# A change to a kernel

A Trainium2 kernel in raw Bass for eight cores. Each change is traced through the code before it is run; then its result is given, and at the end why.

## The inputs

From the reference program:

~~~python
kernel_name = 'mk_prb_d1_jaxref_1024_8d1682'
def setup_inputs(seed: int = 0):
    np.random.seed(seed)
    _w = jnp.asarray
    def _L0_attn_setup():
        import jax, jax.numpy as jnp
        import numpy as np
        HEADS = 16
        DIM_HEAD = 64
        SCALE = 8.0
        NUM_NULL_KV = 2
        NON_CAUSAL_PREFIX = 64
        LN_EPS = 1e-05
        def _l2norm(t):
            n = jnp.sqrt(jnp.sum(t * t, axis=-1, keepdims=True))
            return t / jnp.maximum(n, 1e-12)
        def _layer_norm(x, gamma):
            mu = jnp.mean(x, axis=-1, keepdims=True)
            var = jnp.mean((x - mu) ** 2, axis=-1, keepdims=True)
            return (x - mu) * jax.lax.rsqrt(var + LN_EPS) * gamma
        key = jax.random.key(seed)
        ks = jax.random.split(key, 6)
        b, n, dim = (2, 2048, 1024)
        inner = HEADS * DIM_HEAD
        return {'x': jax.random.normal(ks[0], (b, n, dim), jnp.float32), 'gamma': jnp.ones((dim,), jnp.float32), 'Wq': jax.random.normal(ks[1], (dim, inner), jnp.float32) * dim ** (-0.5), 'Wkv': jax.random.normal(ks[2], (dim, 2 * DIM_HEAD), jnp.float32) * dim ** (-0.5), 'q_scale': jnp.ones((DIM_HEAD,), jnp.float32), 'k_scale': jnp.ones((DIM_HEAD,), jnp.float32), 'null_kv': jax.random.normal(ks[3], (2, NUM_NULL_KV, DIM_HEAD), jnp.float32), 'Wout': jax.random.normal(ks[4], (inner, dim), jnp.float32) * inner ** (-0.5)}
    _L0_attn_in = _L0_attn_setup()
    def _L0_ffn_setup():
        import jax, jax.numpy as jnp
        import numpy as np
        EPS = 1e-05
        def _quantize(W):
            gamma = jnp.mean(jnp.abs(W))
            return jnp.clip(jnp.round(W / (gamma + EPS)), -1.0, 1.0)
        key = jax.random.key(seed)
        k_x, k_w1, k_b1, k_w2, k_b2 = jax.random.split(key, 5)
        n_embd = 1024
        d_ff = 4 * n_embd
        B, S = (4, 4096)
        bound1 = 1.0 / np.sqrt(n_embd)
        bound2 = 1.0 / np.sqrt(d_ff)
        x = jax.random.normal(k_x, (B, S, n_embd), dtype=jnp.float32)
        W1 = jax.random.uniform(k_w1, (d_ff, n_embd), jnp.float32, -bound1, bound1)
        b1 = jax.random.uniform(k_b1, (d_ff,), jnp.float32, -bound1, bound1)
        W2 = jax.random.uniform(k_w2, (n_embd, d_ff), jnp.float32, -bound2, bound2)
        b2 = jax.random.uniform(k_b2, (n_embd,), jnp.float32, -bound2, bound2)
        return {'x': x, 'W1': W1, 'b1': b1, 'W2': W2, 'b2': b2}
    _L0_ffn_in = _L0_ffn_setup()
    _d = {
        "L0_attn_x": _L0_attn_in["x"],
        "L0_attn_gamma": _L0_attn_in["gamma"],
        "L0_attn_Wq": _L0_attn_in["Wq"],
        "L0_attn_Wkv": _L0_attn_in["Wkv"],
        "L0_attn_q_scale": _L0_attn_in["q_scale"],
        "L0_attn_k_scale": _L0_attn_in["k_scale"],
        "L0_attn_null_kv": _L0_attn_in["null_kv"],
        "L0_attn_Wout": _L0_attn_in["Wout"],
        "L0_ffn_W1": _L0_ffn_in["W1"],
        "L0_ffn_b1": _L0_ffn_in["b1"],
        "L0_ffn_W2": _L0_ffn_in["W2"],
        "L0_ffn_b2": _L0_ffn_in["b2"],
    }
    _x0 = _d["L0_attn_x"]
    _d["L0_attn_x"] = jax.random.normal(jax.random.fold_in(jax.random.key(seed), 1), (8, 2048, 1024), dtype=_x0.dtype)
    del _x0
    return _d
~~~

## The kernel

This version passes the check below. Parts that the changes do not touch are left out, as marked.

~~~python
import contextlib
import numpy as np
import ml_dtypes
import concourse.bass as bass
import concourse.mybir as mybir
from concourse.bass_utils import run_bass_kernel_spmd
F32 = mybir.dt.float32
BF16 = mybir.dt.bfloat16
FP8 = mybir.dt.float8e4
F32R = mybir.dt.float32r
AF = mybir.ActivationFunctionType
ALU = mybir.AluOpType
# ... lines 13 to 16 left out
SCALE = 8.0
T, D, H, F, PRE = 2048, 1024, 16, 4096, 64
NT, ND, NF, NB, NP, BW = 16, 8, 32, 4, 8, 512
NJ = 128
def make_consts():
    t = np.arange(128)[None, :]
    kk = np.arange(128)[:, None]
    m0 = kk <= t
    m1 = m0 | ((t < PRE) & (kk < PRE))
    blk = np.zeros((128, 128), np.float32)
# ... lines 27 to 38 stand in the diff
MASKN = {}
for _s, (_b, _p, _c) in enumerate(STEPS):
# ... lines 41 to 44 left out
for _s, (_b, _p, _c) in enumerate(STEPS):
    AVS[_s + (3 if _c == 0 else 2)].append(_s)
for _l in AVS:
    _l.sort()
# ... lines 49 to 147 stand in the diff
for _u in range(NW):
    _l = 8 + _u * 48 // 10
    for _k in range(4):
        put(3, _l + _k, "w", _u, 2 * _k, 2 * _k + 2)
# ... lines 152 to 192 stand in the diff
    else:
# ... lines 194 to 242 stand in the diff
    W2r = dW2T.rearrange("(c p) d -> c p d", p=128)
    stack = contextlib.ExitStack()
    def sem(name):
        return stack.enter_context(nc.semaphore(name))
    def sb(name, shape, dtype):
        return stack.enter_context(nc.sbuf_tensor(name, shape, dtype))
    pst = contextlib.ExitStack()
    ps = pst.enter_context(nc.psum_tensor("ps", [128, 4, 512], F32))
    pav = pst.enter_context(nc.psum_tensor("pav", [128, 2, 512], F32))
# ... lines 252 to 256 left out
    QO = sb("QO", [128, ND, T], BF16)
    Wqb = sb("Wqb", [128, ND, D], BF16)
    stg = sb("stg", [128, 4, D], F32)
    atmp = sb("atmp", [128, D], BF16)
# ... lines 261 to 275 stand in the diff
    nks = sb("nks", [128, 2], F32)
    cmax = sb("cmax", [128, 1], F32)
    negC = sb("negC", [128, 1], F32)
    epsc = sb("epsc", [128, 1], F32)
    tiny = sb("tiny", [128, 1], F32)
    mv = sb("mv", [128, NB, 4, 2], F32)
    lnv = sb("lnv", [128, NB, 4], F32)
# ... lines 283 to 290 stand in the diff
    thr = sb("thr", [128, 2], F32)
# ... lines 292 to 310 stand in the diff
    r2 = contextlib.ExitStack()
    W1q = r2.enter_context(nc.sbuf_tensor("W1q", [128, ND, F], FP8))
    W2q = r2.enter_context(nc.sbuf_tensor("W2q", [128, NF, D], FP8))
    r3 = contextlib.ExitStack()
    attnT = r3.enter_context(nc.sbuf_tensor("attnT", [128, 6, 2, BW], BF16))
    khsT = r3.enter_context(nc.sbuf_tensor("khsT", [128, T], BF16))
    sq = r3.enter_context(nc.sbuf_tensor("sq", [128, 512], F32R))
    rs = r3.enter_context(nc.sbuf_tensor("rs", [128, 512], F32))
    qf = r3.enter_context(nc.sbuf_tensor("qf", [128, 2, 512], F32))
# ... lines 320 to 322 left out
    r3pad = r3.enter_context(nc.sbuf_tensor("r3pad", [128, 8, 1024], BF16))
    xw = r3.enter_context(nc.sbuf_tensor("xw", [128, 4, 512], F32))
# ... lines 325 to 337 stand in the diff
    s_s8r = sem("s_s8r")
    s_cmax = sem("s_cmax")
    s_negC = sem("s_negC")
    s_nksq = sem("s_nksq")
    s_nkmm = sem("s_nkmm")
# ... lines 343 to 352 stand in the diff
    s_wgp = sem("s_wgp")
# ... lines 354 to 359 stand in the diff
    s_mv = sem("s_mv")
    s_lnv = sem("s_lnv")
# ... lines 362 to 365 left out
    s_um = sem("s_um")
    s_sqa = sem("s_sqa")
    s_sqp = sem("s_sqp")
    s_qf = sem("s_qf")
    s_ss = sem("s_ss")
    s_uln = sem("s_uln")
    s_urs = sem("s_urs")
    s_khs = sem("s_khs")
# ... lines 374 to 381 stand in the diff
    s_avs = sem("s_avs")
    s_av = sem("s_av")
# ... lines 384 to 390 left out
    s_gmm = sem("s_gmm")
# ... lines 392 to 406 left out
    def bank(key):
        if key in WBANK:
            return pw[:, WBANK[key], :]
        if key[0] == "cm":
            return pav[:, 0, 256 * key[1]:256 * key[1] + 256]
        if key[0] == "v":
            return pav[:, 1, :]
        return ps[:, 2, :] if key[0] == "q" else ps[:, 3, :]
    def wait_mul(eng, key):
        if key[0] == "k":
            eng.wait_ge(s_khs, key[1] + 1)
        else:
            eng.wait_ge(s_qmul, NP * key[1] + key[2] + 1)
    def work_wait(pe, key):
# ... lines 421 to 438 stand in the diff
            pe.wait_ge(s_thr, 2)
    ACCB = [pav[:, 0, :], pav[:, 1, :], pw[:, 0, :], pw[:, 1, :]]
    def tensor(pe):
# ... lines 442 to 446 left out
                pe.wait_ge(s_xnT[k], 16 * b)
        def stage(s):
# ... lines 449 to 456 stand in the diff
                if g == 1:
                    pe.wait_ge(s_cen, 2)
                pe.wait_ge(s_od, 16)
                for c in range(ND):
                    if g == 0 and c < 4:
# ... lines 462 to 468 stand in the diff
                k = s[1]
                pe.wait_ge(s_id, 16)
                pe.wait_ge(s_xn, k + 1)
# ... lines 472 to 487 stand in the diff
                    work_wait(pe, s[:2])
                    pe.wait_ge(s_wkv, 2)
                    tokens_ready(B)
                for c in range(c0, c1):
                    mm = pe.matmul(bank(s[:2]), Wkk[:, c, :], xnT[:, c, B * BW:(B + 1) * BW],
# ... lines 493 to 521 left out
            elif kind == "ss":
# ... lines 523 to 525 left out
                if key in SQA:
                    pe.wait_ge(s_sqa, SQA[key] + 1)
                else:
                    pe.wait_ge(s_sqp, SQP[key] + 1)
                pe.matmul(bank(s), blkr[:], sq[:], start=True,
                          stop=True).then_inc(s_ss, 1)
# ... lines 532 to 539 stand in the diff
                if c0 == 0:
                    work_wait(pe, s[:2])
                    pe.wait_ge(s_wout, 16)
                    pe.wait_ge(s_oT[i % 4], 16 * (i // 4 + 1))
                for c in range(c0, c1):
                    mm = pe.matmul(bank(s[:2]), QO[:, c, i * 128:(i + 1) * 128], Wqb[:, c, hh * 512:hh * 512 + 512],
                                   start=(c == 0), stop=(c == ND - 1))
                if c1 == ND:
                    mm.then_inc(s_w, 1)
        def scores(st):
            b, p, c = STEPS[st]
            j0 = max(0, c - 4 * b) * 128
            if c == 0:
                pe.wait_ge(s_qmul, NP * b + p + 1)
# ... lines 554 to 561 stand in the diff
        def values(st):
            b, p, c = STEPS[st]
            pr = b * NP + p
            r = max(0, c - 4 * b)
            if c == 0:
                pe.wait_ge(s_v, b + 1)
# ... lines 568 to 575 stand in the diff
                    pe.wait_ge(s_mask, MASKN[st])
                for hh in range(2):
                    mm = pe.matmul(pav[:, hh, qt * 65:qt * 65 + 65],
                                   attnT[:, st % 6, hh, qt * 128:(qt + 1) * 128], vones[:, c, :],
# ... lines 580 to 594 stand in the diff
        for sl in range(NS + LAG):
            if sl < NS:
# ... lines 597 to 602 left out
        for g in range(NB):
            for fc in range(NF):
# ... lines 605 to 612 left out
                mm.then_inc(s_mm1, 1)
            for jj in range(4):
                for hh in range(2):
                    i = g * 4 + jj
# ... lines 617 to 623 stand in the diff
                        pe.wait_ge(s_y, n - 3)
                    if n >= NW:
                        pe.wait_ge(s_oT[jj], 16 * NB)
# ... lines 627 to 629 left out
                    for fc in range(NF):
# ... lines 631 to 634 left out
                        mm = pe.matmul(ACCB[n % 4], h_sb[:, fc, jj * 128:(jj + 1) * 128],
                                       W2q[:, fc, hh * 512:hh * 512 + 512], start=(fc == 0 and n < NW),
                                       stop=(fc == NF - 1))
                    mm.then_inc(s_acc, 1)
# ... lines 639 to 665 stand in the diff
            slot = u % 4
            ve.wait_ge(s_stg[slot], 16 * (u // 4 + 1))
# ... lines 668 to 696 left out
        def stage(s):
# ... lines 698 to 710 left out
            elif kind == "ln3":
# ... lines 712 to 727 left out
                ve.tensor_scalar(xnbf[:, k, :], xr_sb[:, k, :], rstd[:, B, k:k + 1], nmr[:, B, k:k + 1], ALU.mult,
                                 ALU.add).then_inc(s_xn, 1)
# ... lines 730 to 747 stand in the diff
                ve.tensor_copy(vones[:, 4 * B:4 * B + 4, 0:64],
# ... lines 749 to 763 stand in the diff
                                            ALU.mult, ALU.mult).then_inc(s_khs, 1)
                else:
                    b, p = key[1], key[2]
                    ve.tensor_tensor(QO[:, p, b * BW:(b + 1) * BW], src, rs[:],
                                     ALU.mult).then_inc(s_qmul, 1)
# ... lines 769 to 779 left out
                ve.tensor_scalar(thr[:], bank(("g2",))[:, 0:2], 0.5 / (F * D), 0.5 * Q_EPS, ALU.mult,
                                 ALU.add).then_inc(s_thr, 1)
                ve.tensor_scalar(nthr[:], bank(("g2",))[:, 0:2], -0.5 / (F * D), -0.5 * Q_EPS, ALU.mult,
                                 ALU.add).then_inc(s_thr, 1)
# ... lines 784 to 807 left out
        for n in range(2 * NT):
            i, hh = divmod(n, 2)
# ... lines 810 to 812 left out
            ve.tensor_tensor(stg[:, i % 4, hh * 512:hh * 512 + 512], ACCB[n % 4],
# ... lines 814 to 824 stand in the diff
            if kind == "ln2":
                B = s[1]
                if B == 0:
                    k = s[2]
                    ac.wait_ge(s_mv, k + 1)
                    ac.activation(lnv[:, 0, k:k + 1], mv[:, 0, k, 1:2], AF.Ln, bias=epsc[:, 0:1]).then_inc(s_lnv, 1)
# ... lines 831 to 837 left out
            elif kind == "nk":
# ... lines 839 to 841 left out
                ac.activation(nkr[:], nkl[:], AF.Exp, scale=-0.5).then_inc(s_nkr, 1)
            elif kind == "xt":
                k = s[1]
                ac.wait_ge(s_xt, k + 1)
                ac.activation(xnT[:, :, k * 128:(k + 1) * 128], psb[:, k, :].rearrange("p (c t) -> p c t", c=ND),
# ... lines 847 to 883 stand in the diff
            ac.activation(attnT[:, st % 6, :, j0:512], ps[:, 2 * (st % 2):2 * (st % 2) + 2, 0:512 - j0], AF.Exp,
                          bias=negC[:, 0:1]).then_inc(s_exp, 1)
        for s in PREL:
            stage(s)
        ac.wait_ge(s_negC, 1)
# ... lines 889 to 895 left out
        for g in range(NB):
            for fc in range(NF):
# ... lines 898 to 904 left out
                if g == 0 and fc == 24:
                    for j in range(4):
                        ac.wait_ge(s_oT[j], 16 * NB)
                if g > 0 and fc == 0:
# ... lines 909 to 918 stand in the diff
        gp.tensor_copy(Wvb[:], wkv32[:, :, 64:128]).then_inc(s_wkv, 1)
        def stage(s):
            kind = s[0]
# ... lines 922 to 954 stand in the diff
            if st in MASKN:
                b, p, c = STEPS[st]
                j0 = (c - 4 * b) * 128
# ... lines 958 to 963 left out
        gp.dma_start(out=b2_sb[:], in_=db2.broadcast_to([128, D])).then_inc(s_b2, 16)
        gp.wait_ge(s_b2, 16)
        for i in range(NT):
            gp.wait_ge(s_xf[i % 4], 16 * (i // 4 + 1))
            gp.tensor_tensor(stg[:, i % 4, :], stg[:, i % 4, :], b2_sb[:], ALU.add).then_inc(s_xb, 1)
# ... lines 969 to 978 stand in the diff
            nload[0] += 1
            if u >= NJ:
                return
            if u >= 4:
                sy.wait_ge(s_wfree, u - 3)
# ... lines 984 to 986 left out
        def stage(s):
# ... lines 988 to 997 left out
            elif kind == "xld":
                B = s[1]
# ... lines 1000 to 1021 left out
        for sl in range(NS + LAG):
            for s in SCHED[sl]:
                stage(s)
            for st in AVS[sl]:
                pr = pair_end(st)
# ... lines 1027 to 1033 stand in the diff
                        sy.dma_start_transpose(QO[:, :, i * 128:(i + 1) * 128], o_sb[:, k, :]).then_inc(s_oT[k], 16)
        for _ in range(NJ - NJA):
            load()
        sy.wait_ge(s_wfree, NJ)
# ... lines 1038 to 1076 left out
def kernel(L0_attn_x, L0_attn_gamma, L0_attn_Wq, L0_attn_Wkv, L0_attn_q_scale,
           L0_attn_k_scale, L0_attn_null_kv, L0_attn_Wout, L0_ffn_W1, L0_ffn_b1,
           L0_ffn_W2, L0_ffn_b2):
    def arr(a):
        return np.ascontiguousarray(a, dtype=np.float32)
    x = arr(np.asarray(L0_attn_x))
# ... lines 1083 to 1109 stand in the diff
~~~

## The check

Each version is built for the chip and then run in the instruction-level simulator with its race detector on. The run must end, and the outputs must be finite and agree with the reference within bounds. A version can fail by a data race, a semaphore race, a deadlock, NaN or inf, wrong values, a read of memory that it has not written, or a refusal by the build. The simulator fills memory that was never written with NaN and refuses most reads of bytes that still belong to an earlier tile.

## Change 1, to the kernel above

~~~diff
--- before.py
+++ after.py
@@ -27,12 +27,9 @@
     blk[0:64, 0:64] = 1.0
     blk[64:128, 64:128] = 1.0
     return {
-        "c_mask": np.stack([m0, m1], 1).astype(ml_dtypes.bfloat16),
-        "c_ones_d": np.full((128, 128), 1.0 / D, ml_dtypes.bfloat16),
-        "c_ones_f": np.ones((128, 128), np.float32),
-        "c_blk": blk,
         "c_ident": np.eye(128).astype(ml_dtypes.bfloat16),
-    }
+        "c_od_mask": np.concatenate([np.full((128, 128), 1.0 / D), m0, m1], 1).astype(ml_dtypes.bfloat16),
+    }, blk
 STEPS = [(b, p, c) for b in range(NB) for p in range(NP) for c in range(4 * b + 4)]
 NS = len(STEPS)
 FIRST = [STEPS.index((b, 0, 0)) for b in range(NB)] + [NS]
@@ -49,99 +46,87 @@
 def pair_end(st):
     b, p, c = STEPS[st]
     return b * NP + p if c == 4 * b + 3 else None
-NGROUP = [[(0, 2), (2, 4), (4, 6), (6, 8)], [(0, 2), (2, 4), (4, 6), (6, 8)], [(0, 2), (2, 4), (4, 8)], [(0, 8)]]
-NULLS = [(b, g) for b in range(NB) for g in range(len(NGROUP[b]))]
-NIDX = {key: n for n, key in enumerate(NULLS)}
-NCUM = [sum(len(NGROUP[a]) for a in range(b + 1)) for b in range(NB)]
-def null_of(b, p):
-    for g, (p0, p1) in enumerate(NGROUP[b]):
-        if p0 <= p < p1:
-            return NIDX[b, g]
 PREL = [("ln1", 0, 0), ("ln2", 0, 0), ("ln1", 0, 1), ("ln2", 0, 1), ("ln3", 0, 0), ("xt", 0), ("ln1", 0, 2),
         ("ln2", 0, 2), ("ln3", 0, 1), ("xt", 1), ("ln1", 0, 3), ("ln2", 0, 3), ("ln3", 0, 2), ("xt", 2),
-        ("ln3", 0, 3), ("wga", 0), ("wga", 1), ("wgp", 0, 2), ("wga", 2), ("xt", 3), ("wga", 3), ("wgp", 0, 3),
-        ("s8",), ("nk",), ("k", 0, 0, 8), ("cm", 0), ("sq", ("k", 0)), ("cen", 0), ("ss", ("k", 0)), ("rs", ("k", 0)),
-        ("mul", ("k", 0)), ("q", 0, 0, 0, 8), ("sq", ("q", 0, 0)), ("cen", 1), ("v", 0, 0), ("v", 0, 1),
-        ("ss", ("q", 0, 0)), ("rs", ("q", 0, 0)), ("mul", ("q", 0, 0)), ("nulls",),
-        ("q", 0, 1, 0, 4), ("wgp", 1, 0), ("wgp", 1, 1), ("wgp", 1, 2), ("wgp", 1, 3), ("xld", 1)]
+        ("s8",), ("nk",), ("ln3", 0, 3), ("xt", 3), ("wga", 0), ("wga", 1), ("wgp", 0, 2), ("wga", 2), ("wga", 3),
+        ("wgp", 0, 3), ("k", 0, 0, 8), ("sq", ("k", 0)), ("cm", 0), ("cen", 0), ("ss", ("k", 0)), ("ln", ("k", 0)),
+        ("ex", ("k", 0)), ("q", 0, 0, 0, 8), ("sq", ("q", 0, 0)), ("mul", ("k", 0)), ("v", 0, 0), ("v", 0, 1),
+        ("ss", ("q", 0, 0)), ("ln", ("q", 0, 0)), ("ex", ("q", 0, 0)), ("cen", 1), ("mul", ("q", 0, 0)),
+        ("v", 0, 2), ("v", 0, 3), ("q", 0, 1, 0, 8), ("nulls",), ("vev", 0), ("qf", ("q", 0, 1)),
+        ("sq", ("q", 0, 1))]
+PREL += [("wgp", g, j) for g in (1, 2, 3) for j in range(4)] + [("xld", 1)]
 SCHED = [[] for _ in range(NS + LAG)]
+SLOT = {s: -1 for s in PREL}
 def put(b, l, *stage):
     SCHED[FIRST[b] + l].append(stage)
+    SLOT[stage] = FIRST[b] + l
+EARLY = [("k", 0), ("k", 1), ("q", 1, 0)] + [("q", 0, p) for p in range(NP)]
+DIRECT = [("k", 0), ("q", 0, 0)]
 def put_chunk(b, l, key, parts):
     for k in range(parts):
         put(b, l + k, *key, k * 8 // parts, (k + 1) * 8 // parts)
     l += parts
-    if key[1] > 0:
-        put(b, l - 1, "qf", key)
-        l += 1
-    put(b, l - 1, "sq", key)
-    put(b, l, "ss", key)
-    put(b, l, "rs", key)
-    put(b, l + 1, "mul", key)
+    put(b, l, "qf", key)
+    if key in EARLY:
+        put(b, l, "sq", key)
+        put(b, l + 2, "ss", key)
+        put(b, l + 2, "ln", key)
+        put(b, l + 3, "ex", key)
+        put(b, l + 4, "mul", key)
+    else:
+        put(b, l + 1, "sq", key)
+        put(b, l + 3, "ss", key)
+        put(b, l + 4, "ln", key)
+        put(b, l + 5, "ex", key)
+        put(b, l + 6, "mul", key)
 def put_values(b, l, B):
     for k in range(4):
         put(b, l + k // 2, "v", B, k)
     put(b, l + 2, "vev", B)
-def put_null(b, l, B, g):
-    put(b, l, "null", B, g)
-    put(b, l + 1, "nexp", B, g)
 def put_ln(b, l, B, d):
     for k in range(4):
         put(b, l + d * k, "ln1", B, k)
     put(b, l + 4 * d, "ln2", B)
     for k in range(4):
         put(b, l + 4 * d + 1 + d * k, "ln3", B, k)
-put(0, 0, "q", 0, 1, 4, 8)
-put(0, 0, "sq", ("q", 0, 1))
-put(0, 0, "v", 0, 2)
-put(0, 0, "v", 0, 3)
-put(0, 0, "vev", 0)
-put(0, 0, "cm", 1)
-put(0, 0, "cen", 2)
-put(0, 1, "ss", ("q", 0, 1))
-put(0, 1, "rs", ("q", 0, 1))
+put(0, 0, "ss", ("q", 0, 1))
+put(0, 0, "ln", ("q", 0, 1))
+put(0, 1, "ex", ("q", 0, 1))
 put(0, 2, "mul", ("q", 0, 1))
-put(0, 2, "cen", 3)
-put_null(0, 3, 0, 0)
-for _g in (2, 3):
-    for _k in range(4):
-        put(0, 1 + 8 * (_g - 2) + _k, "wgp", _g, _k)
-    put(0, 5 + 8 * (_g - 2), "cm", _g)
-    put(0, 6 + 8 * (_g - 2), "cen", 2 * _g)
-    put(0, 8 + 8 * (_g - 2), "cen", 2 * _g + 1)
-for _p in range(2, NP):
-    put_chunk(0, 4 * _p - 6, ("q", 0, _p), 2)
-    if _p % 2 == 1:
-        put_null(0, 4 * _p - 2, 0, _p // 2)
-put_ln(0, 3, 1, 1)
-put(0, 13, "xld", 2)
-put_values(0, 21, 1)
-put_chunk(0, 24, ("k", 1), 2)
-put_chunk(0, 27, ("q", 1, 0), 2)
-put_chunk(1, 0, ("q", 1, 1), 2)
-put_null(1, 4, 1, 0)
-for _p in range(2, NP):
-    put_chunk(1, 6 * _p - 7, ("q", 1, _p), 4)
-    if _p % 2 == 1:
-        put_null(1, 6 * _p - 1, 1, _p // 2)
+for _g, _l in ((1, -1), (2, 2), (3, 6)):
+    if _g == 1:
+        PREL += [("cm", 1), ("cmc", 1), ("cen", 2)]
+        put(0, 1, "cen", 3)
+    else:
+        put(0, _l, "cm", _g)
+        put(0, _l + 1, "cmc", _g)
+        put(0, _l + 2, "cen", 2 * _g)
+        put(0, _l + 4, "cen", 2 * _g + 1)
+for _p, _l in zip(range(2, NP), (0, 4, 8, 11, 14, 18)):
+    put_chunk(0, _l, ("q", 0, _p), 2)
+put_ln(0, 5, 1, 1)
+put(0, 15, "xld", 2)
+put_chunk(0, 21, ("k", 1), 2)
+put_chunk(0, 24, ("q", 1, 0), 2)
+put_chunk(0, 28, ("q", 1, 1), 2)
+put_values(0, 30, 1)
 put_ln(1, 2, 2, 3)
 put(1, 28, "xld", 3)
-put_values(1, 41, 2)
-put_chunk(1, 44, ("k", 2), 4)
-put_chunk(1, 50, ("q", 2, 0), 4)
-put_chunk(1, 56, ("q", 2, 1), 4)
-put_null(2, 0, 2, 0)
+for _p in range(2, NP):
+    put_chunk(1, 6 * _p - 10, ("q", 1, _p), 4)
+put_chunk(1, 38, ("k", 2), 4)
+put_chunk(1, 44, ("q", 2, 0), 4)
+put_chunk(1, 50, ("q", 2, 1), 4)
+put_values(1, 55, 2)
 put_ln(2, 2, 3, 3)
-for _p in range(2, NP):
-    put_chunk(2, 6 * _p - 11, ("q", 2, _p), 4)
-put_null(2, 14, 2, 1)
-put_null(2, 38, 2, 2)
+put_chunk(1, 57, ("q", 2, 2), 4)
+for _p in range(3, NP):
+    put_chunk(2, 6 * _p - 18, ("q", 2, _p), 4)
 for _p in range(NP):
-    put_chunk(2, 37 + 6 * _p, ("q", 3, _p), 4)
-put(2, 85, "wold")
-put_chunk(2, 85, ("k", 3), 4)
-put_values(2, 91, 3)
-put_null(2, 94, 3, 0)
+    put_chunk(2, 30 + 6 * _p, ("q", 3, _p), 4)
+put(2, 77, "wold")
+put_chunk(2, 78, ("k", 3), 4)
+put_values(2, 86, 3)
 NW = 24
 for _u in range(4):
     put(3, 0, "wx", _u)
@@ -152,41 +137,42 @@
     put(3, _l + 4, "wadd", _u)
     put(3, _l + 5, "wst", _u)
     if _u + 4 < NW:
-        put(3, _l + 9, "wx", _u + 4)
+        put(3, _l + 14, "wx", _u + 4)
 def jobs(b, pairs, locs):
     for p in pairs:
         for l in locs:
             put(b, p * (4 * b + 4) + l, "job")
-jobs(0, range(3, NP), (2,))
-jobs(0, range(5, NP), (3,))
-jobs(1, range(NP), (2, 3, 4, 5))
-jobs(2, range(4), (2, 3, 4, 6, 7, 8))
-put(2, 48, "g1")
-put(2, 49, "g2")
-put(2, 50, "g3")
-jobs(2, range(4, NP), (3, 5, 7, 9))
-jobs(3, range(NP), (2, 4, 7, 10, 12))
+jobs(0, range(4, NP), (2,))
+jobs(1, range(6), (2, 3, 4, 5))
+jobs(1, range(6, NP), (2, 4, 5))
+jobs(2, range(6), (2, 4, 6, 7, 9))
+put(2, 70, "g1")
+put(2, 71, "g2")
+put(2, 73, "g3")
+jobs(2, range(6, NP), (3, 5, 6, 8, 10))
+jobs(3, range(NP), (2, 5, 8, 11))
 ORDER = list(PREL)
 for _s in range(NS + LAG):
     ORDER += SCHED[_s]
-POS = {s: i for i, s in enumerate(ORDER) if s[0] != "job"}
 NJA = sum(1 for s in ORDER if s[0] == "job")
 assert 96 <= NJA <= NJ
 UNITS = [s[1] for s in ORDER if s[0] == "ss"]
 UIDX = {key: n for n, key in enumerate(UNITS)}
 NU = len(UNITS)
-assert [s[1] for s in ORDER if s[0] == "sq"] == [s[1] for s in ORDER if s[0] == "rs"] == UNITS
-assert [s[1] for s in ORDER if s[0] == "mul"] == UNITS
+for _k in ("sq", "ln", "ex", "mul"):
+    assert [s[1] for s in ORDER if s[0] == _k] == UNITS
 assert [s[:-2] for s in ORDER if s[0] in ("k", "q") and s[-1] == 8] == UNITS
-SQP = {key: n for n, key in enumerate(k for k in UNITS if k[1] > 0)}
-SQA = {key: n for n, key in enumerate(k for k in UNITS if k[1] == 0)}
+COPIES = [s[1] for s in ORDER if s[0] == "qf"]
+QF = {key: n for n, key in enumerate(COPIES)}
+SQA = {key: n for n, key in enumerate(k for k in UNITS if k in EARLY)}
+SQP = {key: n for n, key in enumerate(k for k in UNITS if k not in EARLY)}
 WGP = {s[1:]: n for n, s in enumerate(s for s in ORDER if s[0] == "wgp")}
 OWNB = {("cm", 0), ("cm", 1), ("v", 0), ("q", 0, 0), ("ss", ("q", 0, 0))}
-RELEASE = {"null": "nexp", "g2": "g3", "w": "wadd", "v": "vev"}
 WBANK, WPREV = {}, {}
 _last = [None, None]
+_free = [-9, -9]
 for _s in ORDER:
-    if _s[0] in ("null", "g2", "cm", "ss"):
+    if _s[0] in ("g2", "cm", "ss"):
         _key = _s
     elif _s[0] in ("k", "q", "w", "v"):
         _key = _s[:3] if _s[0] == "q" else _s[:2]
@@ -194,49 +180,37 @@
         continue
     if _key in WBANK or _key in OWNB:
         continue
-    def _free(i):
-        k = _last[i]
-        if k is None:
-            return -1
-        if k[0] in ("k", "q"):
-            return POS["mul" if k in SQA else "qf", k]
-        if k[0] == "ss":
-            return POS["rs", k[1]]
-        if k[0] == "cm":
-            return POS["cen", 2 * k[1] + 1]
-        return POS[(RELEASE[k[0]],) + k[1:]]
-    _i = min((0, 1), key=_free)
-    assert _free(_i) < POS[_s], (_key, _last)
+    _i = 0 if _free[0] <= _free[1] else 1
+    assert _free[_i] <= SLOT[_s], (_key, _last)
     WBANK[_key], WPREV[_key] = _i, _last[_i]
     _last[_i] = _key
+    if _key[0] in ("k", "q"):
+        _free[_i] = SLOT["mul" if _key in DIRECT else "qf", _key]
+    elif _key[0] == "ss":
+        _free[_i] = SLOT["ln", _key[1]]
+    else:
+        _free[_i] = SLOT[({"cm": "cmc", "g2": "g3", "w": "wadd", "v": "vev"}[_key[0]],) + _key[1:]]
 def build_program():
     nc = bass.Bass("TRN2", target_bir_lowering=False)
     def din(name, shape):
         return nc.dram_tensor(name, shape, F32, kind="ExternalInput").ap()
     dx = din("x", [T, D])
-    dgamma = din("gamma", [128, ND])
-    dWq = din("Wq", [D, D])
-    dWkv = din("Wkv", [D, 128])
-    dqs2 = din("q_scale", [128, 1])
-    dks2 = din("k_scale", [128, 1])
-    dqsr = din("q_scale_row", [1, 64])
-    dksr = din("k_scale_row", [1, 64])
-    dnk = din("null_k", [128, 2])
-    dvn = din("null_v", [32, H, 65])
+    dWq = din("Wq", [4, 128, ND, 256])
+    dWkv = din("Wkv", [128, ND, 128])
+    dcfr = din("c_fr", [128, 260])
+    dcfp = din("c_fp", [128, 168])
+    dvn = din("null_v", [128, 4, 65])
     dWout = din("Wout", [D, D])
     dW1T = din("W1T", [D, F])
-    db1 = din("b1", [128, NF])
     dW2T = din("W2T", [F, D])
     db2 = din("b2", [1, D])
     dY = nc.dram_tensor("y", [T, D], F32, kind="ExternalOutput").ap()
     dcon = {}
-    for n, a in make_consts().items():
+    for n, a in make_consts()[0].items():
         dt = BF16 if a.dtype == ml_dtypes.bfloat16 else F32
         dcon[n] = nc.dram_tensor(n, list(a.shape), dt, kind="ExternalInput").ap()
     xr = dx.rearrange("(i p) d -> i p d", p=128)
     yr = dY.rearrange("(i p) d -> i p d", p=128)
-    Wqr = dWq.rearrange("(c p) e -> p c e", p=128)
-    Wkvr = dWkv.rearrange("(c p) e -> p c e", p=128)
     Woutr = dWout.rearrange("(c p) e -> p c e", p=128)
     ypr = nc.dram_tensor("ypart", [T, D], F32).ap().rearrange("(i p) d -> i p d", p=128)
     W1r = dW1T.rearrange("(c p) (q f) -> q c p f", p=128, q=4)
@@ -261,15 +235,14 @@
     Wkk = sb("Wkk", [128, ND, 128], BF16)
     Wvb = sb("Wvb", [128, ND, 64], BF16)
     blkr = sb("blkr", [128, 128], F32R)
-    mask = sb("mask", [128, 2, 128], BF16)
-    ones_d = sb("ones_d", [128, 128], BF16)
-    ones_f = sb("ones_f", [128, 128], F32)
-    b1_sb = sb("b1_sb", [128, NF], F32)
-    gam = sb("gam", [128, ND], F32)
-    qs2 = sb("qs2", [128, 1], F32)
-    ks2 = sb("ks2", [128, 1], F32)
+    od_mask = sb("od_mask", [128, 384], BF16)
+    ones_d = od_mask[:, 0:128]
+    mask = od_mask[:, 128:384].rearrange("p (m t) -> p m t", m=2)
+    cfp = sb("cfp", [128, 168], F32)
+    gam = cfp[:, 0:ND]
+    b1_sb = cfp[:, ND:ND + NF]
+    ones_f = cfp[:, 40:168]
     s8col = sb("s8col", [128, 1], F32)
-    nk = sb("nk", [128, 2], F32)
     nksq = sb("nksq", [128, 2], F32)
     nkl = sb("nkl", [128, 2], F32)
     nkr = sb("nkr", [128, 2], F32)
@@ -283,8 +256,8 @@
     rstd = sb("rstd", [128, NB, 4], F32)
     nmr = sb("nmr", [128, NB, 4], F32)
     bst = sb("bst", [128, 4, 2, 6], F32)
-    nexpT = sb("nexpT", [128, 2, BW], BF16)
-    nkst = sb("nkst", [128, 288], BF16)
+    cms = sb("cms", [128, 256], F32)
+    nkz = sb("nkz", [128, 640], BF16)
     rec = sb("rec", [128, 2, 4], F32)
     pabs = sb("pabs", [128, 64], F32)
     gcol = sb("gcol", [128, 2], F32)
@@ -292,19 +265,22 @@
     nthr = sb("nthr", [128, 2], F32)
     r1 = contextlib.ExitStack()
     vones = r1.enter_context(nc.sbuf_tensor("vones", [128, NT, 65], BF16))
-    vn = r1.enter_context(nc.sbuf_tensor("vn", [128, H, 65], BF16))
+    vn = r1.enter_context(nc.sbuf_tensor("vn", [128, 4, 65], BF16))
     r1.close()
     r1 = contextlib.ExitStack()
     b2_sb = r1.enter_context(nc.sbuf_tensor("b2_sb", [128, D], F32))
-    r1pad = r1.enter_context(nc.sbuf_tensor("r1pad", [128, 32], BF16))
     r2 = contextlib.ExitStack()
     wq32 = r2.enter_context(nc.sbuf_tensor("wq32", [128, ND, D], F32))
     xr_sb = r2.enter_context(nc.sbuf_tensor("xr_sb", [128, 4, D], F32))
     xnbf = r2.enter_context(nc.sbuf_tensor("xnbf", [128, 4, D], BF16))
-    qsr = r2.enter_context(nc.sbuf_tensor("qsr", [128, 64], F32))
-    ksr = r2.enter_context(nc.sbuf_tensor("ksr", [128, 64], F32))
+    cfr = r2.enter_context(nc.sbuf_tensor("cfr", [128, 260], F32))
+    blk = cfr[:, 0:128]
+    qsr = cfr[:, 128:192]
+    ksr = cfr[:, 192:256]
+    qs2 = cfr[:, 256:257]
+    ks2 = cfr[:, 257:258]
+    nk = cfr[:, 258:260]
     s8r = r2.enter_context(nc.sbuf_tensor("s8r", [128, 64], F32))
-    blk = r2.enter_context(nc.sbuf_tensor("blk", [128, 128], F32))
     ident = r2.enter_context(nc.sbuf_tensor("ident", [128, 128], BF16))
     wkv32 = r2.enter_context(nc.sbuf_tensor("wkv32", [128, ND, 128], F32))
     r2.close()
@@ -325,13 +301,10 @@
     r3.close()
     r3 = contextlib.ExitStack()
     h_sb = r3.enter_context(nc.sbuf_tensor("h_sb", [128, NF, BW], BF16))
-    s_const = sem("s_const")
-    s_rows = sem("s_rows")
     s_wkvl = sem("s_wkvl")
     s_wkv = sem("s_wkv")
-    s_early = sem("s_early")
-    s_gam = sem("s_gam")
-    s_vnz = sem("s_vnz")
+    s_cfr = sem("s_cfr")
+    s_cfp = sem("s_cfp")
     s_vn = sem("s_vn")
     s_set = sem("s_set")
     s_s8 = sem("s_s8")
@@ -343,10 +316,9 @@
     s_nkl = sem("s_nkl")
     s_nkr = sem("s_nkr")
     s_nks = sem("s_nks")
-    s_nkst = sem("s_nkst")
+    s_nkz = sem("s_nkz")
     s_id = sem("s_id")
     s_od = sem("s_od")
-    s_blk = sem("s_blk")
     s_blkr = sem("s_blkr")
     s_wq = [sem(f"s_wq{g}") for g in range(4)]
     s_wga = sem("s_wga")
@@ -354,6 +326,7 @@
     s_xt = sem("s_xt")
     s_xe = sem("s_xe")
     s_cm = sem("s_cm")
+    s_cmc = sem("s_cmc")
     s_cen = sem("s_cen")
     s_x = [sem(f"s_x{k}") for k in range(4)]
     s_bn = sem("s_bn")
@@ -374,8 +347,6 @@
     s_qmul = sem("s_qmul")
     s_vmm = sem("s_vmm")
     s_v = sem("s_v")
-    s_nsc = sem("s_nsc")
-    s_nexp = sem("s_nexp")
     s_score = sem("s_score")
     s_exp = sem("s_exp")
     s_mask = sem("s_mask")
@@ -421,18 +392,16 @@
         last = WPREV.get(key)
         if last is None:
             return
-        if last[0] == "null":
-            pe.wait_ge(s_nexp, NIDX[last[1:]] + 1)
-        elif last in SQP:
-            pe.wait_ge(s_qf, SQP[last] + 1)
-        elif last in SQA:
+        if last in QF:
+            pe.wait_ge(s_qf, QF[last] + 1)
+        elif last[0] in ("k", "q"):
             wait_mul(pe, last)
         elif last[0] == "ss":
             pe.wait_ge(s_uln, UIDX[last[1]] + 1)
         elif last[0] == "v":
             pe.wait_ge(s_v, last[1] + 1)
         elif last[0] == "cm":
-            pe.wait_ge(s_cen, 2 * last[1] + 2)
+            pe.wait_ge(s_cmc, last[1])
         elif last[0] == "w":
             pe.wait_ge(s_wadd, last[1] + 1)
         else:
@@ -449,8 +418,8 @@
             kind = s[0]
             if kind == "nk":
                 pe.wait_ge(s_nksq, 1)
-                pe.wait_ge(s_blk, 16)
-                pe.matmul(pav[:, 1, 508:510], blk[:], nksq[:], start=True, stop=True).then_inc(s_nkmm, 1)
+                pe.wait_ge(s_cfr, 16)
+                pe.matmul(pav[:, 1, 508:510], blk, nksq[:], start=True, stop=True).then_inc(s_nkmm, 1)
             elif kind == "cm":
                 g = s[1]
                 work_wait(pe, s)
@@ -462,7 +431,7 @@
                         pe.wait_ge(s_wga, c + 1)
                     elif c % 2 == 0:
                         pe.wait_ge(s_wgp, WGP[g, c // 2] + 1)
-                    mm = pe.matmul(bank(s)[:, 0:256], ones_d[:], Wqb[:, c, g * 256:g * 256 + 256],
+                    mm = pe.matmul(bank(s)[:, 0:256], ones_d, Wqb[:, c, g * 256:g * 256 + 256],
                                    start=(c == 0), stop=(c == ND - 1))
                 mm.then_inc(s_cm, 1)
             elif kind == "xt":
@@ -472,16 +441,6 @@
                 for c in range(ND):
                     tr = pe.transpose(psb[:, k, c * 128:(c + 1) * 128], xnbf[:, k, c * 128:(c + 1) * 128], ident[:])
                 tr.then_inc(s_xt, 1)
-            elif kind == "null":
-                b, g = s[1], s[2]
-                p0, p1 = NGROUP[b][g]
-                work_wait(pe, s)
-                pe.wait_ge(s_nkst, 2)
-                pe.wait_ge(s_qmul, NP * b + p1)
-                for p in range(p0, p1):
-                    mm = pe.matmul(bank(s)[0:32, :], nkst[:, 32 * p:32 * p + 32], QO[:, p, b * BW:(b + 1) * BW],
-                                   start=(p == p0), stop=(p == p1 - 1))
-                mm.then_inc(s_nsc, 1)
             elif kind == "k":
                 B, c0, c1 = s[1], s[2], s[3]
                 if c0 == 0:
@@ -532,8 +491,8 @@
             elif kind == "g2":
                 work_wait(pe, s)
                 pe.wait_ge(s_gcol, 2)
-                pe.wait_ge(s_const, 16 * 3)
-                pe.matmul(bank(s)[:, 0:2], ones_f[:], gcol[:], start=True, stop=True).then_inc(s_gmm, 1)
+                pe.wait_ge(s_cfp, 16)
+                pe.matmul(bank(s)[:, 0:2], ones_f, gcol[:], start=True, stop=True).then_inc(s_gmm, 1)
             elif kind == "w":
                 u, c0, c1 = s[1], s[2], s[3]
                 i, hh = divmod(u, 2)
@@ -554,8 +513,19 @@
                 pe.wait_ge(s_khs, b + 1)
             if st >= 2:
                 pe.wait_ge(s_exp, st - 1)
+            o = 0
+            if c == 4 * b + 3:
+                o = 128
+                if st == 3:
+                    pe.wait_ge(s_nkz, 1)
+                for qt in range(4):
+                    for hh in range(2):
+                        pe.matmul(ps[:, 2 * (st % 2) + hh, 0:128],
+                                  nkz[64 * hh:64 * hh + 64, qt * 128:(qt + 1) * 128],
+                                  QO[64 * hh:64 * hh + 64, p, b * BW + qt * 128:b * BW + (qt + 1) * 128],
+                                  start=(qt == 0), stop=(qt == 3))
             for hh in range(2):
-                mm = pe.matmul(ps[:, 2 * (st % 2) + hh, 0:512 - j0],
+                mm = pe.matmul(ps[:, 2 * (st % 2) + hh, o:o + 512 - j0],
                                khsT[64 * hh:64 * hh + 64, c * 128:(c + 1) * 128],
                                QO[64 * hh:64 * hh + 64, p, b * BW + j0:(b + 1) * BW], start=True, stop=True)
             mm.then_inc(s_score, 1)
@@ -568,8 +538,8 @@
                 if pr > 0:
                     pe.wait_ge(s_evac, pr)
                 else:
-                    pe.wait_ge(s_cen, 4)
-                    pe.wait_ge(s_nkl, 1)
+                    pe.wait_ge(s_cmc, 1)
+                    pe.wait_ge(s_cen, 2)
             pe.wait_ge(s_exp, st + 1)
             for qt in range(3, r - 1, -1):
                 if qt == r and st in MASKN:
@@ -580,15 +550,12 @@
                                    start=(c == 0 and qt == 3), stop=False, skip_group_check=True)
             mm.then_inc(s_avs, 1)
             if pair_end(st) is not None:
-                n = null_of(b, p)
-                pe.wait_ge(s_nexp, n + 1)
                 if pr == 0:
                     pe.wait_ge(s_vn, 16)
-                    pe.wait_ge(s_set, 3)
                 for qt in range(4):
                     for hh in range(2):
-                        mm = pe.matmul(pav[:, hh, qt * 65:qt * 65 + 65], nexpT[:, n % 2, qt * 128:(qt + 1) * 128],
-                                       vn[:, 2 * p + hh, :], start=False, stop=True, skip_group_check=True)
+                        mm = pe.matmul(pav[:, hh, qt * 65:qt * 65 + 65], attnT[:, st % 6, hh, 256:384],
+                                       vn[:, qt, :], start=False, stop=True, skip_group_check=True)
                 mm.then_inc(s_av, 1)
         for s in PREL:
             stage(s)
@@ -617,7 +584,6 @@
                     n = 2 * i + hh
                     if n == 0:
                         pe.wait_ge(s_evac, NB * NP)
-                        pe.wait_ge(s_nexp, len(NULLS))
                         pe.wait_ge(s_thr, 2)
                         pe.wait_ge(s_wadd, NW)
                     if n >= 4:
@@ -639,27 +605,22 @@
     def vector(ve):
         ve.memset(epsc[:], LN_EPS).then_inc(s_set, 1)
         ve.memset(tiny[:], TINY).then_inc(s_set, 1)
-        ve.memset(nexpT[:], 0.0).then_inc(s_set, 1)
         ve.memset(vones[:, :, 64:65], 1.0).then_inc(s_set, 1)
-        ve.memset(nkst[:], 0.0).then_inc(s_set, 1)
+        ve.memset(nkz[:], 0.0).then_inc(s_set, 1)
         njob = [0]
         def nulls():
-            ve.wait_ge(s_rows, 32)
-            ve.scalar_tensor_tensor(s8r[:], qsr[:], SCALE, ksr[:], ALU.mult, ALU.mult).then_inc(s_s8r, 1)
+            ve.scalar_tensor_tensor(s8r[:], qsr, SCALE, ksr, ALU.mult, ALU.mult).then_inc(s_s8r, 1)
             ve.wait_ge(s_s8r, 1)
             ve.reduce_max(cmax[:], s8r[:], axis=AX.X, apply_absolute_value=True).then_inc(s_cmax, 1)
             ve.wait_ge(s_cmax, 1)
             ve.tensor_scalar(negC[:], cmax[:], -1.0, None, ALU.mult).then_inc(s_negC, 1)
             ve.wait_ge(s_nkr, 1)
             ve.wait_ge(s_s8, 1)
-            ve.scalar_tensor_tensor(nks[:], nk[:], s8col[:, 0:1], nkr[:], ALU.mult, ALU.mult).then_inc(s_nks, 1)
+            ve.scalar_tensor_tensor(nks[:], nk, s8col[:, 0:1], nkr[:], ALU.mult, ALU.mult).then_inc(s_nks, 1)
             ve.wait_ge(s_nks, 1)
-            ve.wait_ge(s_set, 5)
-            win = nkst[:].rearrange("k (g s) -> k g s", s=36)
-            for hh in range(2):
-                r0 = 64 * hh
-                ve.tensor_copy(win[r0:r0 + 64, :, 2 * hh:2 * hh + 2],
-                               nks[r0:r0 + 64, :].unsqueeze(1).broadcast_to([64, 8, 2])).then_inc(s_nkst, 1)
+            ve.wait_ge(s_set, 4)
+            ve.tensor_copy(nkz[:].rearrange("k (g s) -> k g s", s=160)[:, :, 0:2],
+                           nks[:].unsqueeze(1).broadcast_to([128, 4, 2])).then_inc(s_nkz, 1)
         def job():
             u = njob[0]
             njob[0] += 1
@@ -730,18 +691,28 @@
             elif kind == "nulls":
                 nulls()
             elif kind == "s8":
-                ve.wait_ge(s_early, 16 * 3)
-                ve.scalar_tensor_tensor(s8col[:], qs2[:], SCALE, ks2[:], ALU.mult, ALU.mult).then_inc(s_s8, 1)
-                ve.wait_ge(s_blk, 16)
-                ve.tensor_copy(blkr[:], blk[:]).then_inc(s_blkr, 1)
+                ve.wait_ge(s_cfr, 16)
+                ve.scalar_tensor_tensor(s8col[:], qs2, SCALE, ks2, ALU.mult, ALU.mult).then_inc(s_s8, 1)
+                ve.tensor_copy(blkr[:], blk).then_inc(s_blkr, 1)
             elif kind == "nk":
-                ve.tensor_tensor(nksq[:], nk[:], nk[:], ALU.mult).then_inc(s_nksq, 1)
+                ve.tensor_tensor(nksq[:], nk, nk, ALU.mult).then_inc(s_nksq, 1)
+            elif kind == "cmc":
+                g = s[1]
+                ve.wait_ge(s_cm, g + 1)
+                if g > 1:
+                    ve.wait_ge(s_cen, 2 * g)
+                ve.tensor_copy(cms[:], bank(("cm", g))[:, 0:256]).then_inc(s_cmc, 1)
             elif kind == "cen":
                 p = s[1]
-                ve.wait_ge(s_cm, p // 2 + 1)
+                if p < 2:
+                    ve.wait_ge(s_cm, 1)
+                    m = bank(("cm", 0))
+                else:
+                    ve.wait_ge(s_cmc, p // 2)
+                    m = cms[:]
                 w = Wqb[:, :, p * 128:(p + 1) * 128]
-                m = bank(("cm", p // 2))[:, 128 * (p % 2):128 * (p % 2) + 128]
-                ve.tensor_tensor(w, w, m.unsqueeze(1).broadcast_to([128, ND, 128]), ALU.subtract).then_inc(s_cen, 1)
+                ve.tensor_tensor(w, w, m[:, 128 * (p % 2):128 * (p % 2) + 128].unsqueeze(1).broadcast_to(
+                    [128, ND, 128]), ALU.subtract).then_inc(s_cen, 1)
             elif kind == "vev":
                 B = s[1]
                 ve.wait_ge(s_vmm, B + 1)
@@ -749,15 +720,16 @@
                                bank(("v", B))[:, 0:256].rearrange("p (k e) -> p k e", k=4)).then_inc(s_v, 1)
             elif kind == "qf":
                 key = s[1]
+                n = QF[key]
                 ve.wait_ge(s_um, UIDX[key] + 1)
-                if SQP[key] >= 2:
-                    wait_mul(ve, UNITS[UIDX[key] - 2])
-                ve.tensor_copy(qf[:, SQP[key] % 2, :], bank(key)).then_inc(s_qf, 1)
-            elif kind == "mul" and (s[1] in SQA or s[1][0] == "k"):
+                if n >= 2:
+                    wait_mul(ve, COPIES[n - 2])
+                ve.tensor_copy(qf[:, n % 2, :], bank(key)).then_inc(s_qf, 1)
+            elif kind == "mul" and (s[1] in EARLY or s[1][0] == "k"):
                 key = s[1]
                 u = UIDX[key]
                 ve.wait_ge(s_urs, u + 1)
-                src = bank(key) if key in SQA else qf[:, SQP[key] % 2, :]
+                src = bank(key) if key in DIRECT else qf[:, QF[key] % 2, :]
                 if key[0] == "k":
                     ve.wait_ge(s_s8, 1)
                     ve.scalar_tensor_tensor(khsT[:, key[1] * BW:(key[1] + 1) * BW], src, s8col[:, 0:1], rs[:],
@@ -814,11 +786,9 @@
                              stg[:, i % 4, hh * 512:hh * 512 + 512], ALU.add).then_inc(s_y, 1)
     def scalar(ac):
         ac.dma_start(out=ident[:], in_=dcon["c_ident"]).then_inc(s_id, 16)
-        ac.dma_start(out=gam[:], in_=dgamma).then_inc(s_gam, 16)
-        ac.dma_start(out=ones_d[:], in_=dcon["c_ones_d"]).then_inc(s_od, 16)
-        ac.dma_start(out=blk[:], in_=dcon["c_blk"]).then_inc(s_blk, 16)
-        for t, src in ((qs2, dqs2), (ks2, dks2), (nk, dnk)):
-            ac.dma_start(out=t[:], in_=src).then_inc(s_early, 16)
+        ac.dma_start(out=cfp[:], in_=dcfp).then_inc(s_cfp, 16)
+        ac.dma_start(out=cfr[:], in_=dcfr).then_inc(s_cfr, 16)
+        ac.dma_start(out=od_mask[:], in_=dcon["c_od_mask"]).then_inc(s_od, 16)
         ac.wait_ge(s_set, 2)
         def stage(s):
             kind = s[0]
@@ -847,37 +817,34 @@
                               AF.Copy).then_inc(s_xe, 1)
             elif kind == "wga":
                 c = s[1]
-                ac.wait_ge(s_gam, 16)
+                ac.wait_ge(s_cfp, 16)
                 ac.wait_ge(s_wq[0], 16)
                 ac.mul(Wqb[:, c, 0:256], wq32[:, c, 0:256], gam[:, c:c + 1]).then_inc(s_wga, 1)
             elif kind == "sq" and s[1] in SQA:
-                u = UIDX[s[1]]
-                ac.wait_ge(s_um, u + 1)
+                key = s[1]
+                u = UIDX[key]
+                if key in DIRECT:
+                    ac.wait_ge(s_um, u + 1)
+                    src = bank(key)
+                else:
+                    ac.wait_ge(s_qf, QF[key] + 1)
+                    src = qf[:, QF[key] % 2, :]
                 if u > 0:
                     ac.wait_ge(s_ss, u)
-                ac.activation(sq[:], bank(s[1]), AF.Square).then_inc(s_sqa, 1)
-            elif kind == "rs":
+                ac.activation(sq[:], src, AF.Square).then_inc(s_sqa, 1)
+            elif kind == "ln":
                 u = UIDX[s[1]]
                 ac.wait_ge(s_ss, u + 1)
                 if u > 0:
                     wait_mul(ac, UNITS[u - 1])
                 ac.activation(rs[:], bank(("ss", s[1])), AF.Ln, bias=tiny[:, 0:1]).then_inc(s_uln, 1)
+            elif kind == "ex":
+                u = UIDX[s[1]]
                 ac.wait_ge(s_uln, u + 1)
                 ac.activation(rs[:], rs[:], AF.Exp, scale=-0.5).then_inc(s_urs, 1)
-            elif kind == "nexp":
-                b, g = s[1], s[2]
-                n = NIDX[b, g]
-                ac.wait_ge(s_nsc, n + 1)
-                ac.wait_ge(s_set, 3)
-                ac.wait_ge(s_negC, 1)
-                if n >= 2:
-                    b2, g2 = NULLS[n - 2]
-                    ac.wait_ge(s_av, NP * b2 + NGROUP[b2][g2][1])
-                ac.activation(nexpT[0:32, n % 2, :], bank(("null", b, g))[0:32, :], AF.Exp,
-                              bias=negC[0:32, 0:1]).then_inc(s_nexp, 1)
         def exps(st):
             b, p, c = STEPS[st]
-            j0 = max(0, c - 4 * b) * 128
+            j0 = min(256, max(0, c - 4 * b) * 128)
             ac.wait_ge(s_score, st + 1)
             if st >= 6:
                 ac.wait_ge(s_avs, st - 5)
@@ -909,10 +876,6 @@
                     ac.wait_ge(s_acc, 8 * g)
                 ac.activation(h_sb[:, fc, :], ps[:, k % 4, :], AF.Relu, bias=b1_sb[:, fc:fc + 1]).then_inc(s_h, 1)
     def gpsimd(gp):
-        gp.wait_ge(s_x[1], 16)
-        gp.dma_start(out=qsr[:], in_=dqsr.broadcast_to([128, 64])).then_inc(s_rows, 16)
-        gp.dma_start(out=ksr[:], in_=dksr.broadcast_to([128, 64])).then_inc(s_rows, 16)
-        gp.memset(vn[:], 0.0).then_inc(s_vnz, 1)
         gp.wait_ge(s_wkvl, 16)
         gp.tensor_copy(Wkk[:].rearrange("p c (e d) -> p c e d", e=2),
                        wkv32[:, :, 0:64].unsqueeze(2).broadcast_to([128, ND, 2, 64])).then_inc(s_wkv, 1)
@@ -922,33 +885,30 @@
             if kind == "wgp":
                 g, j = s[1], s[2]
                 if WGP[g, j] == 0:
-                    gp.wait_ge(s_gam, 16)
+                    gp.wait_ge(s_cfp, 16)
                 gp.wait_ge(s_wq[g], 16)
                 gp.tensor_tensor(Wqb[:, 2 * j:2 * j + 2, g * 256:g * 256 + 256],
                                  wq32[:, 2 * j:2 * j + 2, g * 256:g * 256 + 256],
                                  gam[:, 2 * j:2 * j + 2].unsqueeze(2).broadcast_to([128, 2, 256]),
                                  ALU.mult).then_inc(s_wgp, 1)
                 if (g, j) == (0, 3):
-                    for t, src in ((mask, dcon["c_mask"]), (ones_f, dcon["c_ones_f"]), (b1_sb, db1)):
-                        gp.dma_start(out=t[:], in_=src).then_inc(s_const, 16)
-                    gp.wait_ge(s_vnz, 1)
-                    gp.dma_start(out=vn[0:32, :, :], in_=dvn).then_inc(s_vn, 16)
+                    gp.dma_start(out=vn[:], in_=dvn).then_inc(s_vn, 16)
             elif kind == "sq" and s[1] in SQP:
-                u, n = UIDX[s[1]], SQP[s[1]]
+                u, n = UIDX[s[1]], QF[s[1]]
                 gp.wait_ge(s_qf, n + 1)
                 gp.wait_ge(s_ss, u)
                 gp.tensor_tensor(sq[:], qf[:, n % 2, :], qf[:, n % 2, :], ALU.mult).then_inc(s_sqp, 1)
             elif kind == "mul" and s[1] in SQP and s[1][0] == "q":
                 b, p = s[1][1], s[1][2]
                 gp.wait_ge(s_urs, UIDX[s[1]] + 1)
-                gp.tensor_tensor(QO[:, p, b * BW:(b + 1) * BW], qf[:, SQP[s[1]] % 2, :], rs[:],
+                gp.tensor_tensor(QO[:, p, b * BW:(b + 1) * BW], qf[:, QF[s[1]] % 2, :], rs[:],
                                  ALU.mult).then_inc(s_qmul, 1)
             elif kind == "wold":
                 gp.wait_ge(s_um, NU - 1)
                 gp.dma_start(out=Wqb[:], in_=Woutr).then_inc(s_wout, 16)
         for s in PREL:
             stage(s)
-        gp.wait_ge(s_const, 16 * 3)
+        gp.wait_ge(s_od, 16)
         for st in range(NS):
             for s in SCHED[st]:
                 stage(s)
@@ -969,10 +929,9 @@
     def sync(sy):
         for k in range(4):
             sy.dma_start(out=xr_sb[:, k, :], in_=xr[k]).then_inc(s_x[k], 16)
-        sy.dma_start(out=wkv32[:], in_=Wkvr).then_inc(s_wkvl, 16)
+        sy.dma_start(out=wkv32[:], in_=dWkv).then_inc(s_wkvl, 16)
         for g in range(4):
-            sy.dma_start(out=wq32[:, :, g * 256:g * 256 + 256],
-                         in_=Wqr[:, :, g * 256:g * 256 + 256]).then_inc(s_wq[g], 16)
+            sy.dma_start(out=wq32[:, :, g * 256:g * 256 + 256], in_=dWq[g]).then_inc(s_wq[g], 16)
         nload = [0]
         def load():
             u = nload[0]
@@ -1027,7 +986,6 @@
                 if pr is not None and pr % NP == NP - 1:
                     b = pr // NP
                     sy.wait_ge(s_score, FIRST[b + 1])
-                    sy.wait_ge(s_nsc, NCUM[b])
                     sy.wait_ge(s_evac, pr + 1)
                     for k in range(4):
                         i = 4 * b + k
@@ -1083,27 +1041,27 @@
     B = x.shape[0]
     nc = _get_prog()
     qs, ks, nkv = arr(L0_attn_q_scale), arr(L0_attn_k_scale), arr(L0_attn_null_kv)
-    null_v = np.zeros((32, H, 65), np.float32)
-    for h in range(H):
-        null_v[2 * h:2 * h + 2, h, 0:64] = nkv[1]
-        null_v[2 * h:2 * h + 2, h, 64] = 1.0
+    null_v = np.zeros((128, 4, 65), np.float32)
+    for t in range(4):
+        null_v[32 * t:32 * t + 2, t, 0:64] = nkv[1]
+        null_v[32 * t:32 * t + 2, t, 64] = 1.0
+    consts, blk = make_consts()
+    nk = np.concatenate([nkv[0].T, nkv[0].T], axis=0)
     shared = {
-        "gamma": arr(arr(L0_attn_gamma).reshape(ND, 128).T),
-        "Wq": arr(L0_attn_Wq),
-        "Wkv": arr(L0_attn_Wkv),
-        "q_scale": arr(np.concatenate([qs, qs]).reshape(128, 1)),
-        "k_scale": arr(np.concatenate([ks, ks]).reshape(128, 1)),
-        "q_scale_row": arr(qs.reshape(1, 64)),
-        "k_scale_row": arr(ks.reshape(1, 64)),
-        "null_k": arr(np.concatenate([nkv[0].T, nkv[0].T], axis=0)),
+        "Wq": arr(arr(L0_attn_Wq).reshape(ND, 128, 4, 256).transpose(2, 1, 0, 3)),
+        "Wkv": arr(arr(L0_attn_Wkv).reshape(ND, 128, 128).transpose(1, 0, 2)),
+        "c_fr": arr(np.concatenate([blk, np.tile(qs, (128, 1)), np.tile(ks, (128, 1)),
+                                   np.concatenate([qs, qs]).reshape(128, 1),
+                                   np.concatenate([ks, ks]).reshape(128, 1), nk], axis=1)),
+        "c_fp": arr(np.concatenate([arr(L0_attn_gamma).reshape(ND, 128).T, arr(L0_ffn_b1).reshape(NF, 128).T,
+                                   np.ones((128, 128), np.float32)], axis=1)),
         "null_v": null_v,
         "Wout": arr(L0_attn_Wout),
         "W1T": arr(arr(L0_ffn_W1).T),
-        "b1": arr(arr(L0_ffn_b1).reshape(NF, 128).T),
         "W2T": arr(arr(L0_ffn_W2).T),
         "b2": arr(arr(L0_ffn_b2).reshape(1, D)),
     }
-    shared.update(make_consts())
+    shared.update(consts)
     in_maps = [dict(shared, x=np.ascontiguousarray(x[b])) for b in range(B)]
     res = run_bass_kernel_spmd(nc, in_maps, core_ids=list(range(B)))
     return np.stack([r["y"] for r in res.results], axis=0)
~~~

### Trace

1. Hunks in order.
- Constants: `c_od_mask` [128,384] replaces mask and ones_d; `blk` is returned separately.
- Schedule: the `null`/`nexp` stages go. `rs` splits into `ln` and `ex`, `cmc` is new, EARLY decides who squares and who multiplies the q chunks, and DIRECT whether the bank or the `qf` copy is read. Job slots move.
- pw allocator: uses `_free` and `SLOT` with `<=`.
- Inputs: merged into `c_fr`, `c_fp` and repacked `Wq`, `Wkv`, `null_v`.
- SBUF: `od_mask`, `cfp`, `cfr`, `cms` and `nkz` are new; `nexpT`, `nkst` and pads go.
- PE: null scores enter the last step's ps bank, and null values read attnT 256:384.
- ACT: exps clamps j0 at 256. DVE: gains `cmc`. GP and sync: lose waits.

2. Host layouts. `c_fr` is 128+64+64+1+1+2 = 260 and `c_fp` is 8+32+128 = 168, both matching their views. Wq as (c,p,g,e) transposed (2,1,0,3) is [4,128,8,256], equal to the slice of `wq32`. The mask view `(m t)` yields m0 then m1. `vn` is a casting DMA issued from gpsimd, the side the Trainium skill requires for casts.

3. Null scores. `nkz` is 640 wide with values at 160g and 160g+1. Slice `qt*128` puts them at column 32qt within the slice (160qt−128qt). The four matmuls (`start=(qt == 0)`) therefore leave null scores of query tile qt on partitions 32qt and 32qt+1, and 0 elsewhere. `null_v` is nonzero on exactly `32*t:32*t+2, t`, so the other rows contribute exp(negC)·0. The arithmetic holds. Row tiles hh=0 and hh=1 write different banks, `2*(st % 2) + hh`.

4. Does the main matmul with `start=True` at column 128 destroy the null part? For c=4b+3, j0=384, so it writes 128:256 of the same bank. The Trainium skill on PSUM says first_mm clears bits over the bank, not data, and the null group is already stopped. exps takes j0=256: ps 0:256 goes to attnT 256:512, so nulls land in 256:384 and keys in 384:512, where qt=3 reads them. For c=4b+2, j0 was already 256.

5. Is the attnT slot released too early? `mm.then_inc(s_avs, 1)` precedes the null-value matmuls, and exps(st+6) waits only `s_avs >= st+1` from that side. It also waits `s_score >= st+7`. values(st) stands at slot st+2 (c≠0) and scores(st+6) at slot st+6 on PE. The Trainium skill on TensorE says MATMULs complete in program order, so that score increment follows the null reads. The `s_score` wait closes it. The later `h_sb` writes consume mm1 products issued after all values; the exact waits there are left out.

6. Reads of nulls: values waits `s_exp, st + 1` at the top, `s_vn` at pr=0, and `s_nkz` at st=3. The tensor_copy into nkz waits `s_set, 4`, and there are exactly four memsets (epsc, tiny, vones, nkz). The removed `s_nsc` wait before o_sb transposes overwrite QO is covered: null scores precede the `s_score` increment.

7. Removed `s_nkl` wait before pav bank 1 is written. ACT runs nk before `sq` of k0 in PREL, and nkr consumes nkl. PE `ss` of k0 waits s_sqa, and v(0,0) follows it on PE. Thus the read at 508:510 is over before the bank is written.

8. cm and cen. cm0 and cm1 share pav bank 0; cm1 waits `s_cen, 2`, so no DVE read overlaps. cmc1 waits s_cm 2, and values(0) waits `s_cmc, 1`. For cms: cen 2,3 wait s_cmc 1; cmc2 waits s_cen 4; cen 4,5 wait 2; cmc3 waits 6. s_cen order is 0,1,2 (PREL), 3 at slot 1, 4 at 4, 5 at 6, 6 at 8, 7 at 10. q(0,p) starts at 0,4,8,11,14,18 for p=2..7, each after its cen.

9. Unit chain. q(0,2): matmul 0–1, qf and sq 2, ss and ln 4, ex 5, mul 6, needed at 8. q(0,7): mul 24, needed at 28. q(1,0): mul 30, needed at 32. q(1,1): mul 36 on GP, needed at 40. rs is reused only after `wait_mul(ac, UNITS[u - 1])`, sq after `s_ss >= u`, and qf after `wait_mul(ve, COPIES[n - 2])`. This chain also orders DVE and GP increments of s_qmul.

10. pw banks by hand. k0→0, ss k0→1, q01→0 (waits s_khs), ss q01→0 after qf, q02→1, cm2→0 (frees 3), ss q02→1, q03→0, cm3→1 (frees 7), ss q03→0, q04→1, q05→0 at 11, ss q04→1 at 12. Each release lies before its successor. Later, v1 at 30 finds a bank free since 28. At slot 89 the bank of v2 frees in the same slot, but vev was put before q22.

11. A tighter equality: g2 at 96+71=167 frees with g3 at 169, and ss of q(3,6) stands at 169, put before g3. Can PE wait on a stage that itself waits? `pe.wait_ge(s_thr, 2)` needs g3, which needs g2 from slot 167; no other DVE stage stands in that slot ahead of g3. The pair-end values also fall at 169, after the ss on PE. If DVE evacuated before its stages, it would cycle. That DVE loop is left out; the printed sync loop runs stages, then AVS. With that order it proceeds; no printed line shows a cycle.

12. Jobs. Before g1: 4+24+6+30 = 64, the last at 60+9 < 70. The next is at 72+3 = 75, after g3 at 73. Then 10 and 32 give 106, within the 96..128 assert. `wold` at 77 follows q(3,7), whose matmuls end at 75.

13. wx(u+4) at l+14 follows wst(u) at l+5 and precedes its wadd near l+23; u=19 gives slot 113 of 128.

14. Space. Fixed buffers lose about 4080 bytes and gain 768+672+1024+1280 = 3744. Early r2 is 62992 bytes, under the 65536 of W1q and W2q. vones plus vn is 2600, under b2_sb's 4096. Nothing grows.

15. Forecast: no printed line yields a fault. The riskiest new access is the null-value read of attnT after s_avs, closed by exps' `ac.wait_ge(s_score, st + 1)`. The residual doubt is the unseen DVE order at slot 169. A pass is expected.

Verdict before the run: it passes the check (chance of passing: 80 in 100).

### Result

The version passed the check. It also gave the right result on a Trainium2 chip.

## Why change 1 passed

A near version deadlocked:

~~~text
DeadlockException: Deadlock detected!
simulate(): machine quiescent with 5 timeline(s) still parked — deadlock:
  Core 0: DVE waits for an instruction of its own.
  Core 0: DVE is stuck at I-8369 (EventSemaphore, just before kernel.py:748): s_wfree (Sem170) is 63 and must be >= 64. DVE I-8373 (TensorReduce, kernel.py:630) would add 1, but comes 4 instructions after this wait, on the same engine; 64 more instructions would add to it.
[cut]
~~~

From that version to this one:

~~~diff
--- before.py
+++ after.py
@@ -147,8 +147,8 @@
 jobs(1, range(6, NP), (2, 4, 5))
 jobs(2, range(6), (2, 4, 6, 7, 9))
-put(2, 68, "g1")
-put(2, 69, "g2")
-put(2, 71, "g3")
-jobs(2, range(6, NP), (2, 4, 6, 8, 10))
+put(2, 70, "g1")
+put(2, 71, "g2")
+put(2, 73, "g3")
+jobs(2, range(6, NP), (3, 5, 6, 8, 10))
 jobs(3, range(NP), (2, 5, 8, 11))
 ORDER = list(PREL)
~~~

One place that breaks is the position of `g1` among the `job` stages. The message shows a DVE wait that needs `s_wfree` at 64. It does not name `g1`, and the wait itself is not printed; that the wait belongs to `g1` follows from the diff and from the count below. Jobs are DVE stages, and the message says the next missing increment comes from a TensorReduce on the same engine.

Jobs scheduled before it number 4 + 24 + 6 + 30 = 64. The last comes from `jobs(2, range(6), (2, 4, 6, 7, 9))`, pair 5, local slot 60 + 9 = 69. With `put(2, 70, "g1")` all 64 are ahead of the wait.

The near version had `put(2, 68, "g1")`. At slot 68 only 63 jobs precede it, which is the message's "63 and must be >= 64". The 64th, I-8373, stood 4 instructions behind wait I-8369 on the same engine, so the wait could never be met. The Trainium skill gives VectorE a strict FIFO queue. The message's "64 more instructions" are the rest of `NJ = 128`.

In the kernel before the change, 8 + 32 + 24 = 64 jobs ended at local slot 36 + 8 = 44, ahead of `put(2, 48, "g1")`.

The trace in hindsight. The forecast was right. Step 12 decided it: its count of 64 jobs ending at 69, before 70, is exactly what the near version's 63 at slot 68 violated. It never names the `s_wfree` wait, which is not printed.

Step 14 is false in "Nothing grows": the early r2 set goes from 62976 to 62992 bytes, still under 65536. The other numbers recount correctly. Step 6 words the `s_nkz` wait as one of values; `if st == 3:` with that wait stands in `scores`, ahead of the matmuls that read `nkz`. Step 3 gives every other row as exp(negC)·0, but the null rows of the other query tiles hold the exp of a real score; the zeros of `null_v` remove those too. Step 1 says pads go; only `r1pad` goes, and `r3pad` stays.

Step 11 left open the DVE order at slot 169, on left-out lines; the run shows no cycle there. Step 5 left the exact waits before `h_sb` writes unseen, and the run reported no race there. Step 7 rested partly on the left-out ACT `nk` lines.

To carry over. When a schedule change moves a stage that waits on a count made by stages of the same in-order engine, count the producers placed ahead of it and check that the total reaches the wait's value.
